# Moving the block-diagonal spread of the normalised nodes (xb into xbm) from the Pool engine to the Scalar engine

A Trainium2 kernel in raw Bass, reviewed for correctness before it was run.

## The reference

~~~python
import numpy as np
import jax
import jax.numpy as jnp
def _softmax(x, axis=-1):
    return jax.nn.softmax(x, axis=axis)
def _gelu(x):
    return jax.nn.gelu(x, approximate=True)
def _silu(x):
    return jax.nn.silu(x)
def _sigmoid(x):
    return jax.nn.sigmoid(x)
def _layernorm(x, axis=-1, eps=1e-05):
    m = jnp.mean(x, axis=axis, keepdims=True)
    v = jnp.var(x, axis=axis, keepdims=True)
    return (x - m) / jnp.sqrt(v + eps)
def _scatter_add(tgt, idx, src, axis=0):
    return tgt.at[idx].add(src)
def _segment_sum(src, seg, n):
    return jax.ops.segment_sum(src, seg, n)
kernel_name = 'mk_conv_seq_d2_conv_nchw96_r4_8a7427'
def setup_inputs(seed: int=0):
    np.random.seed(seed)
    _w = jnp.asarray
    def _rec_inputs():
        import jax
        import jax.numpy as jnp
        _gk = jax.random.key(seed)
        x = 7.572e-06 + 1 * jax.random.normal(jax.random.fold_in(_gk, 1), (32, 24, 56, 56), jnp.float32)
        return x
    x = _rec_inputs()
    def _L0_conv_setup():
        import jax, jax.numpy as jnp
        import numpy as np
        LN_EPS = 1e-05
        key = jax.random.key(seed)
        ks = jax.random.split(key, 8)
        dim, B, H, W = (24, 32, 56, 56)
        return {'x': jax.random.normal(ks[0], (B, dim, H, W), jnp.float32), 'conv_w': jax.random.normal(ks[1], (dim, 1, 7, 7), jnp.float32) * 0.05, 'conv_b': jax.random.normal(ks[2], (dim,), jnp.float32) * 0.05, 'ln_g': jnp.ones((dim,), jnp.float32), 'ln_b': jnp.zeros((dim,), jnp.float32), 'w1': jax.random.normal(ks[3], (dim, 4 * dim), jnp.float32) * 0.05, 'b1': jax.random.normal(ks[4], (4 * dim,), jnp.float32) * 0.05, 'w2': jax.random.normal(ks[5], (4 * dim, dim), jnp.float32) * 0.05, 'b2': jax.random.normal(ks[6], (dim,), jnp.float32) * 0.05, 'layer_scale': jnp.ones((dim, 1, 1), jnp.float32)}
    _L0_conv_all = _L0_conv_setup()
    _L0_conv_in = {k: v for k, v in _L0_conv_all.items() if k in ('conv_w', 'conv_b', 'ln_g', 'ln_b', 'w1', 'b1', 'w2', 'b2', 'layer_scale')}
    del _L0_conv_all
    def _L1_conv_setup():
        import jax, jax.numpy as jnp
        import numpy as np
        WS = 8
        K = 9
        BN_EPS = 1e-05
        def conv1x1(x, w, b):
            return jnp.einsum('bchw,oc->bohw', x, w) + b[None, :, None, None]
        def affine(x, s, t):
            return x * s[None, :, None, None] + t[None, :, None, None]
        def window_partition(x, ws):
            B, C, H, W = x.shape
            x = x.reshape(B, C, H // ws, ws, W // ws, ws)
            x = x.transpose(0, 2, 4, 1, 3, 5)
            return x.reshape(-1, C, ws, ws)
        def window_reverse(win, ws, B, H, W):
            C = win.shape[1]
            x = win.reshape(B, H // ws, W // ws, C, ws, ws)
            x = x.transpose(0, 3, 1, 4, 2, 5)
            return x.reshape(B, C, H, W)
        def knn_idx(nodes, k):
            nrm = jnp.maximum(jnp.linalg.norm(nodes, axis=-1, keepdims=True), 1e-12)
            xn = nodes / nrm
            sq = jnp.sum(xn * xn, axis=-1, keepdims=True)
            dist = sq - 2.0 * jnp.einsum('bnc,bmc->bnm', xn, xn) + sq.transpose(0, 2, 1)
            _, idx = jax.lax.top_k(-dist, k)
            return idx
        key = jax.random.key(seed)
        ks = jax.random.split(key, 16)
        B, C, H, W = (16, 24, 16, 16)
        O = 2 * C
        def bn(k1, k2, n):
            g = 1.0 + 0.1 * jax.random.normal(k1, (n,), jnp.float32)
            b = 0.1 * jax.random.normal(k2, (n,), jnp.float32)
            return (g, b)
        x = jax.random.normal(ks[0], (B, C, H, W), jnp.float32)
        fc1_w = 0.05 * jax.random.normal(ks[1], (C, C), jnp.float32)
        fc1_b = 0.02 * jax.random.normal(ks[2], (C,), jnp.float32)
        fc1_s, fc1_t = bn(ks[3], ks[4], C)
        ew = 0.05 * jax.random.normal(ks[5], (O, 2 * C), jnp.float32)
        eb = 0.02 * jax.random.normal(ks[6], (O,), jnp.float32)
        es, et = bn(ks[7], ks[8], O)
        fc2_w = 0.05 * jax.random.normal(ks[9], (C, O), jnp.float32)
        fc2_b = 0.02 * jax.random.normal(ks[10], (C,), jnp.float32)
        fc2_s, fc2_t = bn(ks[11], ks[12], C)
        return {'x': x, 'fc1_w': fc1_w, 'fc1_b': fc1_b, 'fc1_s': fc1_s, 'fc1_t': fc1_t, 'ew': ew, 'eb': eb, 'es': es, 'et': et, 'fc2_w': fc2_w, 'fc2_b': fc2_b, 'fc2_s': fc2_s, 'fc2_t': fc2_t}
    _L1_conv_all = _L1_conv_setup()
    _L1_conv_in = {k: v for k, v in _L1_conv_all.items() if k in ('fc1_w', 'fc1_b', 'fc1_s', 'fc1_t', 'ew', 'eb', 'es', 'et', 'fc2_w', 'fc2_b', 'fc2_s', 'fc2_t')}
    del _L1_conv_all
    return {'x': x, 'L0_conv_conv_w': _L0_conv_in['conv_w'], 'L0_conv_conv_b': _L0_conv_in['conv_b'], 'L0_conv_ln_g': _L0_conv_in['ln_g'], 'L0_conv_ln_b': _L0_conv_in['ln_b'], 'L0_conv_w1': _L0_conv_in['w1'], 'L0_conv_b1': _L0_conv_in['b1'], 'L0_conv_w2': _L0_conv_in['w2'], 'L0_conv_b2': _L0_conv_in['b2'], 'L0_conv_layer_scale': _L0_conv_in['layer_scale'], 'L1_conv_fc1_w': _L1_conv_in['fc1_w'], 'L1_conv_fc1_b': _L1_conv_in['fc1_b'], 'L1_conv_fc1_s': _L1_conv_in['fc1_s'], 'L1_conv_fc1_t': _L1_conv_in['fc1_t'], 'L1_conv_ew': _L1_conv_in['ew'], 'L1_conv_eb': _L1_conv_in['eb'], 'L1_conv_es': _L1_conv_in['es'], 'L1_conv_et': _L1_conv_in['et'], 'L1_conv_fc2_w': _L1_conv_in['fc2_w'], 'L1_conv_fc2_b': _L1_conv_in['fc2_b'], 'L1_conv_fc2_s': _L1_conv_in['fc2_s'], 'L1_conv_fc2_t': _L1_conv_in['fc2_t']}
def reference(x, L0_conv_conv_w, L0_conv_conv_b, L0_conv_ln_g, L0_conv_ln_b, L0_conv_w1, L0_conv_b1, L0_conv_w2, L0_conv_b2, L0_conv_layer_scale, L1_conv_fc1_w, L1_conv_fc1_b, L1_conv_fc1_s, L1_conv_fc1_t, L1_conv_ew, L1_conv_eb, L1_conv_es, L1_conv_et, L1_conv_fc2_w, L1_conv_fc2_b, L1_conv_fc2_s, L1_conv_fc2_t):
    import jax
    import jax.numpy as jnp
    def _L0_conv_ref(x, conv_w, conv_b, ln_g, ln_b, w1, b1, w2, b2, layer_scale):
        import jax, jax.numpy as jnp
        import numpy as np
        LN_EPS = 1e-05
        dim = x.shape[1]
        h = jax.lax.conv_general_dilated(x, conv_w, window_strides=(1, 1), padding=((3, 3), (3, 3)), dimension_numbers=('NCHW', 'OIHW', 'NCHW'), feature_group_count=dim)
        h = h + conv_b[None, :, None, None]
        h = jnp.transpose(h, (0, 2, 3, 1))
        mu = jnp.mean(h, axis=-1, keepdims=True)
        var = jnp.var(h, axis=-1, keepdims=True)
        h = (h - mu) * jax.lax.rsqrt(var + LN_EPS) * ln_g + ln_b
        h = jax.nn.gelu(jnp.einsum('bhwc,cf->bhwf', h, w1) + b1, approximate=False)
        h = jnp.einsum('bhwf,fc->bhwc', h, w2) + b2
        h = jnp.transpose(h, (0, 3, 1, 2)) * layer_scale[None]
        return h + x
    def _L1_conv_ref(x, fc1_w, fc1_b, fc1_s, fc1_t, ew, eb, es, et, fc2_w, fc2_b, fc2_s, fc2_t):
        import jax, jax.numpy as jnp
        import numpy as np
        WS = 8
        K = 9
        BN_EPS = 1e-05
        def conv1x1(x, w, b):
            return jnp.einsum('bchw,oc->bohw', x, w) + b[None, :, None, None]
        def affine(x, s, t):
            return x * s[None, :, None, None] + t[None, :, None, None]
        def window_partition(x, ws):
            B, C, H, W = x.shape
            x = x.reshape(B, C, H // ws, ws, W // ws, ws)
            x = x.transpose(0, 2, 4, 1, 3, 5)
            return x.reshape(-1, C, ws, ws)
        def window_reverse(win, ws, B, H, W):
            C = win.shape[1]
            x = win.reshape(B, H // ws, W // ws, C, ws, ws)
            x = x.transpose(0, 3, 1, 4, 2, 5)
            return x.reshape(B, C, H, W)
        def knn_idx(nodes, k):
            nrm = jnp.maximum(jnp.linalg.norm(nodes, axis=-1, keepdims=True), 1e-12)
            xn = nodes / nrm
            sq = jnp.sum(xn * xn, axis=-1, keepdims=True)
            dist = sq - 2.0 * jnp.einsum('bnc,bmc->bnm', xn, xn) + sq.transpose(0, 2, 1)
            _, idx = jax.lax.top_k(-dist, k)
            return idx
        B, C, H, W = x.shape
        tmp = x
        y = affine(conv1x1(x, fc1_w, fc1_b), fc1_s, fc1_t)
        win = window_partition(y, WS)
        Bw = win.shape[0]
        nodes = win.reshape(Bw, C, WS * WS).transpose(0, 2, 1)
        idx = jax.lax.stop_gradient(knn_idx(nodes, K))
        x_j = jax.vmap(lambda n, i: n[i])(nodes, idx)
        x_i = nodes[:, :, None, :]
        feat = jnp.concatenate([jnp.broadcast_to(x_i, x_j.shape), x_j - x_i], axis=-1)
        h = jnp.einsum('bnkc,oc->bnko', feat, ew) + eb
        h = h * es + et
        h = jax.nn.gelu(h, approximate=False)
        h = jnp.max(h, axis=2)
        O = h.shape[-1]
        win_out = h.transpose(0, 2, 1).reshape(Bw, O, WS, WS)
        y = window_reverse(win_out, WS, B, H, W)
        y = affine(conv1x1(y, fc2_w, fc2_b), fc2_s, fc2_t)
        return y + tmp
    def _gn(v, G=32, eps=1e-05):
        B_, C_, H_, W_ = v.shape
        g = v.reshape(B_, G, C_ // G, H_, W_)
        m = jnp.mean(g, axis=(2, 3, 4), keepdims=True)
        s = jnp.var(g, axis=(2, 3, 4), keepdims=True)
        return ((g - m) / jnp.sqrt(s + eps)).reshape(v.shape)
    def _ln_c(v, eps=1e-06):
        m = jnp.mean(v, axis=1, keepdims=True)
        s = jnp.var(v, axis=1, keepdims=True)
        return (v - m) / jnp.sqrt(s + eps)
    def _ln_t(v, eps=1e-05):
        m = jnp.mean(v, axis=-1, keepdims=True)
        s = jnp.var(v, axis=-1, keepdims=True)
        return (v - m) / jnp.sqrt(s + eps)
    def _to_tokens(v):
        B_, C_, H_, W_ = v.shape
        return v.reshape(B_, C_, H_ * W_).transpose(0, 2, 1)
    def _from_tokens(t, like):
        B_, C_, H_, W_ = like.shape
        return t.transpose(0, 2, 1).reshape(B_, C_, H_, W_)
    x = _L0_conv_ref(x, L0_conv_conv_w, L0_conv_conv_b, L0_conv_ln_g, L0_conv_ln_b, L0_conv_w1, L0_conv_b1, L0_conv_w2, L0_conv_b2, L0_conv_layer_scale)
    x = _L1_conv_ref(x, L1_conv_fc1_w, L1_conv_fc1_b, L1_conv_fc1_s, L1_conv_fc1_t, L1_conv_ew, L1_conv_eb, L1_conv_es, L1_conv_et, L1_conv_fc2_w, L1_conv_fc2_b, L1_conv_fc2_s, L1_conv_fc2_t)
    return x
_drawn_inputs = setup_inputs
def setup_inputs(seed=0):
    import zlib
    import numpy as np
    out = dict(_drawn_inputs(seed))
    spreads = {'L0_conv_ln_g': (1.0, 0.6), 'L0_conv_ln_b': (0.0, 0.8), 'L0_conv_layer_scale': (1.0, 0.6)}
    factors = {'L0_conv_conv_b': 6.103,
     'L0_conv_b1': 4.429,
     'L1_conv_fc1_w': 3.466,
     'L1_conv_fc1_b': 8.0,
     'L1_conv_fc1_s': 8.0,
     'L1_conv_fc1_t': 8.0,
     'L1_conv_ew': 3.184,
     'L1_conv_eb': 27.186,
     'L1_conv_es': 8.0,
     'L1_conv_et': 28.544,
     'L1_conv_fc2_s': 8.0,
     'L1_conv_fc2_b': 63.76,
     'L1_conv_fc2_t': 64.0}
    for name, (base, spread) in spreads.items():
        noise = np.random.default_rng([zlib.crc32(name.encode()), seed]).standard_normal(out[name].shape)
        drawn = base * np.exp(spread * noise) if base else spread * noise
        out[name] = jnp.asarray(drawn.astype(out[name].dtype))
    for name, factor in factors.items():
        out[name] = (out[name] * factor).astype(out[name].dtype)
    return out
~~~

## The kernel before

This version failed with a data race:

~~~text
RaceCondition: Serialization hazard (Pool instruction with Q7 core 2 reading SBUF partitions 32-47 then Pool instruction with Q7 core 0 reading SBUF partitions 32-47): the earlier instruction is Pool instruction #135 and engine Pool is only synchronized with Pool instructions through #134 when the current instruction issues; two Q7 cores both reading, or both writing, the same 16 SBUF partitions at the same time can corrupt data and hang the Pool engine (seen on trn2 hardware). Make the Pool engine wait for the earlier instruction's completion before it issues the current one.
Earlier instruction:
I-891 :  PL TensorTensor wait:S[g_geg_done]>=3 out=[dt.float32@hq_set:[[512, 96], [1, 512]]] in=[dt.float32@red9_set:[[512, 96], [1, 512]], dt.float32@qs_set+256:[[512, 96], [0, 2], [1, 256]]] op=AluOpType.add  update:S[g_addq_done]++1
Current instruction:
I-893 :  PL TensorCopy out=[dt.float32@xbm_set+233024:[[7168, 32], [256, 14], [1, 64]]] in=[dt.float32@xb_set+28672:[[896, 32], [1, 896]]] 
~~~

Parts that the change does not touch are left out, as marked.

~~~python
import concourse.bass as bass
import concourse.mybir as mybir
from contextlib import ExitStack
B, C, HW = 32, 24, 56
F = 4 * C
O = 2 * C
KS = 7
PAD = KS // 2
WS = 8
NN = WS * WS
NB = 8
IMG = HW * HW
CHAN = C * IMG
G = 4
Q = B // (2 * G)
SR = WS
L = SR * HW
NS = HW // SR
NI = Q * NS
NSTEP = 2 * NI
WX = HW // WS
NU = NI * WX
CP = C // 2
ZL = 2 * HW - 1
NEG = -1.0e30
TAKEN = 1.0e30
COLS = {}
# ... lines 28 to 37 left out
NCOL = _at
def build(nc, x, zfilt, params, out):
    F32, BF = mybir.dt.float32, mybir.dt.bfloat16
    ALU, ACT = mybir.AluOpType, mybir.ActivationFunctionType
    ctx = ExitStack()
    with ctx:
        def sb(name, shape, dt=F32):
            return ctx.enter_context(nc.sbuf_tensor(name, shape, dt))
        def sem(name):
            return ctx.enter_context(nc.semaphore(name))
        def at_least(eng, s, count):
            if isinstance(count, int) and count <= 0:
                return
            eng.wait_ge(s, count)
        conv_d = nc.dram_tensor("conv_d", (C, HW, B, HW), F32, kind="Internal").ap()
        x1_d = nc.dram_tensor("x1_d", (NI, G, 2 * C, L), F32, kind="Internal").ap()
# ... lines 54 to 57 left out
        KC = 2 * HW
# ... lines 59 to 61 left out
        NBUF = 4
# ... lines 63 to 90 left out
        xa = sb("xa", [128, 2, 2, L])
        xb = sb("xb", [128, 2, L])
        xbm = sb("xbm", [128, 2, 2, WX, G, NN])
        sq2 = sb("sq2", [128, 2, L])
        nv = sb("nv", [128, 2, L])
# ... lines 96 to 109 left out
        bank = ctx.enter_context(nc.psum_tensor("bank", [128, 8, 512], F32))
# ... lines 111 to 122 left out
        for name in ("fc1_mm", "y_done", "ysq_done", "norm_mm", "nv_done", "rn_done", "xa_done", "xasq_done", "half_mm",
                     "xb_done", "xbm_done", "dist_mm", "p_mm", "hi_done", "res1_mm", "mid_done", "res2_mm", "lo_done", "t8_done",
                     "rep_done", "mask_done", "mt_mm", "mts_done", "slot_mm", "slot_done", "onehot_done", "gat_mm",
                     "red_done", "self_mm", "node_done", "q_done", "addq_done",
# ... lines 127 to 131 left out
        CH = 4
        CL = B // CH * HW
        block = ctx.enter_context(nc.Block())
        @block.sync
        def _(sp):
            sp.dma_start(par[:, :], params).then_inc(par_in, 16)
            sp.wait_ge(zeroed, 1)
            def load_pair(cp, b):
                for k in range(2):
                    sp.dma_start(xrow[b][k * HW:(k + 1) * HW, :, PAD:PAD + HW],
                                 x[:, 2 * cp + k, :, :].rearrange("b h w -> h b w")).then_inc(conv_in[b], 16)
                    src = zfilt[2 * cp + k, :, 0:HW]
                    band = bass.AP(tensor=src.tensor, offset=src.offset, ap=[[1, HW], [ZL, KS], [1, HW]])
                    sp.dma_start(toep[b][k * HW:(k + 1) * HW, :, k * HW:(k + 1) * HW], band
                                 ).then_inc(conv_in[b], 16)
            def store_pair(cp, b, n):
                sp.wait_ge(conv_evac_a, 2 * (n + 1))
                sp.wait_ge(conv_evac_v, 2 * (n + 1))
                sp.dma_start(conv_d[bass.ds(2 * cp, 2), :, :, :].rearrange("c h b w -> (c h) (b w)"), cvo[b][:, :]
                             ).then_inc(conv_out[b], 16)
            load_pair(0, 0)
            load_pair(1, 1)
            with sp.Fori(0, CP // 2 - 1) as j:
                for b in range(2):
                    sp.wait_ge(conv_mm, 2 * j + b + 1)
                    load_pair(2 * j + b + 2, b)
                    store_pair(2 * j + b, b, 2 * j + b)
            for b in range(2):
                store_pair(CP - 2 + b, b, CP - 2 + b)
            for b in range(2):
                sp.wait_ge(conv_out[b], 16 * (CP // 2))
            sp.wait_ge(zeroed, 2)
            def load_step(m, r):
                i, u = m // 2, r % 2
                q, st = i // NS, i % NS
                at_least(sp, ctr_d, m - NBUF + 1)
                for g in range(G):
                    sp.dma_start(ht[32 * g:32 * g + C, r, :].rearrange("p (h w) -> p h w", w=HW),
                                 conv_d[:, bass.ds((NS - 1) * SR - SR * st, SR), 8 * q + 2 * g + u, :]).then_inc(h_in[r], 16)
                at_least(sp, x1_dn, m - NBUF + 1)
                for g in range(G):
                    sp.dma_start(xt[32 * g:32 * g + C, r, :],
                                 x[8 * q + 2 * g + u, :, bass.ts(st, SR), :].rearrange("c h w -> c (h w)")
                                 ).then_inc(x_in[r], 16)
            def store_step(m, r):
                i, u = m // 2, r % 2
                sp.wait_ge(x1_dn, m + 1)
                for g in range(G):
                    sp.dma_start(x1_d[i, g, u * C:(u + 1) * C, :], x1o[32 * g:32 * g + C, r, :]).then_inc(x1_out[r], 16)
            for r in range(NBUF):
                load_step(r, r)
            with sp.Fori(0, NSTEP // NBUF - 1) as j:
                for r in range(NBUF):
                    store_step(NBUF * j + r, r)
                    load_step_m = NBUF * j + (NBUF + r)
                    load_step(load_step_m, r)
            for r in range(NBUF):
                store_step(NSTEP - NBUF + r, r)
            for r in range(NBUF):
                sp.wait_ge(x1_out[r], 16 * G * (NSTEP // NBUF))
            def load_iter(i, b):
                at_least(sp, s["fc1_mm"], 2 * (i - 1))
                for g in range(G):
                    sp.dma_start(x1t[32 * g:32 * g + C, b, :, :],
                                 x1_d[i, g, :, :].rearrange("(u c) l -> c u l", u=2)).then_inc(x1t_in[b], 16)
            def load_res(i, b):
                at_least(sp, s["fin_done"], 2 * (i - 1))
                for h in range(2):
                    sp.dma_start(x1r[64 * h:64 * h + 2 * C, b, :, :],
                                 x1_d[i, h:G:2, :, :].rearrange("g p l -> p g l")).then_inc(x1r_in[b], 16)
            def store_iter(i, b):
                q, st = i // NS, i % NS
                sp.wait_ge(s["fin_done"], 2 * (i + 1))
                for h in range(2):
                    for gp in range(2):
                        dst = out[bass.ds(8 * q + 4 * gp + 2 * h, 2), :, bass.ts(st, SR), :]
                        sp.dma_start(dst.rearrange("b c h w -> (b c) (h w)"), outs[64 * h:64 * h + 2 * C, b, gp, :]
                                     ).then_inc(final_out[b], 16)
            for b in range(2):
                load_iter(b, b)
                load_res(b, b)
            with sp.Fori(0, NI // 2 - 1) as j:
                for b in range(2):
                    load_iter(2 * j + (b + 2), b)
                    store_iter(2 * j + b, b)
                    load_res(2 * j + (b + 2), b)
            for b in range(2):
                store_iter(NI - 2 + b, b)
            for b in range(2):
                sp.wait_ge(final_out[b], 64 * (NI // 2))
        @block.gpsimd
        def _(pool):
            for b in range(2):
                nc.gpsimd.memset(toep[b][:, :, :], 0.0)
                last = nc.gpsimd.memset(xrow[b][:, :, :], 0.0)
            last.then_inc(zeroed, 1)
            nc.gpsimd.memset(mhalf[:, :], -0.5).then_inc(mhalf_set, 1)
            for t in (ht, xt):
                last = nc.gpsimd.memset(t[:, :, :], 0.0)
            last.then_inc(zeroed, 1)
            nc.gpsimd.memset(xbm[:, :, :, :, :, :], 0.0)
            nc.gpsimd.memset(pb[:, :, :, :, :], 0.0).then_inc(zeroed, 1)
            pool.wait_ge(mhalf_set, 1)
            with pool.Fori(0, NSTEP) as m:
                pool.wait_ge(ve_d, m + 1)
                pool.wait_ge(hn_d, m)
                nc.gpsimd.tensor_tensor(rs[:, :], ve[:, :], mhalf[:, 0:L], ALU.pow).then_inc(pow_d, 1)
            def inv_norm(i):
                pool.wait_ge(s["nv_done"], 2 * (i + 1))
                at_least(pool, s["xa_done"], i)
                nc.gpsimd.tensor_tensor(rn[:, :, :], nv[:, :, :], mhalf[:, :].rearrange("p (u l) -> p u l", u=2),
                                        ALU.pow).then_inc(s["rn_done"], 1)
            def wait_xb(i):
                pool.wait_ge(s["xb_done"], 2 * (i + 1))
                at_least(pool, s["dist_mm"], WX * (i - 1))
            def spread_xb(i, b):
                for g in range(G):
                    last = nc.gpsimd.tensor_copy(xbm[32 * g:32 * g + 32, b, :, :, g, :],
                                                 xb[32 * g:32 * g + 32, :, :].rearrange("p u (w i) -> p u w i", w=WX))
                last.then_inc(s["xbm_done"], 1)
            def add_q(n, k):
                pool.wait_ge(s["q_done"], n + 1)
                pool.wait_ge(s["node_done"], n + 1)
                at_least(pool, s["geg_done"], n)
                nc.gpsimd.tensor_tensor(hq[:, :, :, :].rearrange("p h g i -> p h (g i)"),
                                        red9[:, :, :, :].rearrange("p h g i -> p h (g i)"),
                                        qs[:, k, :, :].rearrange("p g i -> p (g i)").unsqueeze(1).broadcast_to(
                                            [2 * O, 2, G * NN]), ALU.add).then_inc(s["addq_done"], 1)
            def pool_slot(n, i, r, add=True, pre=True):
                if pre and r % WX == 4:
                    wait_xb(i + 1)
                if add:
                    add_q(n - 1, (r + 1) % 2)
                if pre and r % WX == 1:
                    inv_norm(i + 1)
                if pre and r % WX == 4:
                    spread_xb(i + 1, (r // WX + 1) % 2)
            inv_norm(0)
            wait_xb(0)
            spread_xb(0, 0)
            for r in range(2 * WX):
                pool_slot(r, r // WX, r, add=r > 0)
            with pool.Fori(1, NI // 2 - 1) as j:
                for r in range(2 * WX):
                    pool_slot(2 * WX * j + r, 2 * j + r // WX, r)
            for r in range(2 * WX):
                pool_slot(NU - 2 * WX + r, NI - 2 + r // WX, r, pre=r < WX)
            add_q(NU - 1, 1)
        @block.scalar
        def _(act):
            act.wait_ge(par_in, 16)
            with act.Fori(0, CP // 2) as j:
                for b in range(2):
                    act.wait_ge(conv_mm, 2 * j + b + 1)
                    act.wait_ge(conv_out[b], 16 * j)
                    for ch in range(2):
                        nc.scalar.activation(cvo[b][:, ch * CL:(ch + 1) * CL], bank[0:KC, 4 * b + ch, 0:CL], ACT.Identity,
                                             bias=P("conv_b")[0:KC, bass.ds(2 * j + b, 1)], scale=1.0
                                             ).then_inc(conv_evac_a, 1)
            def square(m, r):
                act.wait_ge(ctr_d, m + 1)
                nc.scalar.activation(sq[:, :], bank[:, r % 2, 0:L], ACT.Square).then_inc(sq_d, 1)
            def gelu(m, r):
                for t in range(3):
                    act.wait_ge(mm1_d, 3 * m + (t + 1))
                    nc.scalar.activation(gl[:, t, :], bank[:, 3 + t, 0:L], ACT.Gelu, bias=b1s[:, t:t + 1], scale=1.0
                                         ).then_inc(gelu_d, 1)
            act.wait_ge(ready, 1)
            act.wait_ge(zeroed, 3)
            square(0, 0)
            with act.Fori(0, NSTEP // 2 - 1) as j:
                for r in range(2):
                    square(2 * j + (r + 1), r + 1)
                    gelu(2 * j + r, r)
            square(NSTEP - 1, 1)
            gelu(NSTEP - 2, 0)
            gelu(NSTEP - 1, 1)
            def make_y(i, b):
                for u in range(2):
                    act.wait_ge(s["fc1_mm"], 2 * i + (u + 1))
                    nc.scalar.activation(yb[:, b, :, u, :], bank[:, 6 + u, 0:L].rearrange("p (w i) -> p w i", w=WX), ACT.Identity, bias=c1[:, 0:1],
                                         scale=P("s1")).then_inc(s["y_done"], 1)
                act.wait_ge(s["y_done"], 2 * (i + 1))
                nc.scalar.activation(sq2[:, :, :].rearrange("p u (w i) -> p u w i", w=WX),
                                     yb[:, b, :, :, :].rearrange("p w u i -> p u w i"), ACT.Square).then_inc(s["ysq_done"], 1)
            def square_xa(i, b):
                act.wait_ge(s["xa_done"], i + 1)
                act.wait_ge(s["norm_mm"], 2 * (i + 1))
                nc.scalar.activation(sq2[:, :, :], xa[:, b, :, :], ACT.Square).then_inc(s["xasq_done"], 1)
            def split(n, k, part, waits, done):
                act.wait_ge(waits, n + 1)
                src = bank[:, 3, 0:G * O].rearrange("p (g o) -> p g o", g=G)
                for u in range(2):
                    last = nc.scalar.copy(pb[64 * u:64 * u + 64, k, part, :, u * O:(u + 1) * O],
                                          src[64 * u:64 * u + 64, :, :])
                last.then_inc(done, 1)
            def act_slot(n, i, r, gather=True, add=True, ahead1=True, pre=True):
                wx, b = r % WX, r // WX
                if ahead1:
                    split(n + 1, (r + 1) % 2, 0, s["p_mm"], s["hi_done"])
                if ahead1:
                    split(n + 1, (r + 1) % 2, 1, s["res1_mm"], s["mid_done"])
                if ahead1:
                    act.wait_ge(s["mt_mm"], n + 2)
                    nc.scalar.copy(mts[:, :], bank[:, 4, 0:G * NN]).then_inc(s["mts_done"], 1)
                    split(n + 1, (r + 1) % 2, 2, s["res2_mm"], s["lo_done"])
                if ahead1:
                    act.wait_ge(s["slot_mm"], n + 2)
                    nc.scalar.copy(slot[:, (r + 1) % 2, :, :].rearrange("p g i -> p (g i)"),
                                   bank[:, 4, G * NN:2 * G * NN]).then_inc(s["slot_done"], 1)
                if gather:
                    act.wait_ge(s["self_mm"], n + 1)
                    at_least(act, s["addq_done"], n - 1)
                    nc.scalar.copy(qs[:, r % 2, :, :].rearrange("p g i -> p (g i)"), bank[0:2 * O, 5, G * NN:2 * G * NN]
                                   ).then_inc(s["q_done"], 1)
                if add:
                    act.wait_ge(s["addq_done"], n)
                    at_least(act, s["og_done"], n - 1)
                    nc.scalar.activation(gg[:, :, :, :], hq[:, :, :, :], ACT.Gelu, bias=gb[0:2 * O, 0:1], scale=1.0
                                         ).then_inc(s["geg_done"], 1)
                if pre and wx == 0:
                    make_y(i + 1, (b + 1) % 2)
                if pre and wx == 2:
                    square_xa(i + 1, (b + 1) % 2)
            make_y(0, 0)
            square_xa(0, 0)
            act_slot(-1, -1, 13, gather=False, add=False, pre=False)
            for r in range(2 * WX):
                act_slot(r, r // WX, r, add=r > 0)
            with act.Fori(1, NI // 2 - 1) as j:
                for r in range(2 * WX):
                    act_slot(2 * WX * j + r, 2 * j + r // WX, r)
            for r in range(2 * WX):
                n = NU - 2 * WX + r
                act_slot(n, NI - 2 + r // WX, r, ahead1=n + 1 < NU, pre=r < WX)
            act_slot(NU, NI, 0, gather=False, ahead1=False, pre=False)
        @block.vector
        def _(dve):
            dve.wait_ge(par_in, 16)
            with dve.Fori(0, CP // 2) as j:
                for b in range(2):
                    dve.wait_ge(conv_mm, 2 * j + b + 1)
                    dve.wait_ge(conv_out[b], 16 * j)
                    for ch in range(2, 4):
                        nc.vector.tensor_scalar(cvo[b][:, ch * CL:(ch + 1) * CL], bank[0:KC, 4 * b + ch, 0:CL],
                                                P("conv_b")[0:KC, bass.ds(2 * j + b, 1)], None, ALU.add
                                                ).then_inc(conv_evac_v, 1)
            dve.wait_ge(lnb_dot, 1)
            nc.vector.tensor_tensor(b1s[:, :], bank[:, 6, 0:3], P("b1"), ALU.add)
            nc.vector.tensor_scalar(w1g[:, :, :].rearrange("p t m -> p (t m)"), P("w1"), P("ln_g"), None, ALU.mult)
            for t in range(3):
                nc.vector.tensor_tensor(w2s[:, t, :], P("w2")[:, 128 * t:128 * t + 128], P("ls_row"), ALU.mult)
            nc.vector.tensor_tensor(b2s[:, :], P("b2"), P("ls"), ALU.mult)
            nc.vector.scalar_tensor_tensor(c1[:, :], P("b1f"), P("s1"), P("t1"), ALU.mult, ALU.add)
            nc.vector.tensor_tensor(wp[:, :].rearrange("p (g o) -> p g o", g=G), P("wb").rearrange("p (g o) -> p g o", g=G),
                                    P("es_row").unsqueeze(1).broadcast_to([128, G, O]), ALU.mult)
            wqf = wq[:, :, :, :].rearrange("p g u m -> p (g u m)")
            nc.vector.tensor_tensor(wqf, P("wa_q"), P("wb_q"), ALU.subtract).then_inc(s["rep_done"], 1)
            dve.wait_ge(s["rep_done"], 1)
            wqv = wq[:, :, :, :].rearrange("p g u (v o) -> p (g u v) o", v=2)
            nc.vector.tensor_tensor(wqv, wqv, P("es_row").unsqueeze(1).broadcast_to([128, 4 * G, O]), ALU.mult)
            nc.vector.scalar_tensor_tensor(gb[:, :], P("eb"), P("es"), P("et"), ALU.mult, ALU.add)
            nc.vector.tensor_tensor(f2[:, :], P("fc2"), P("s2_row"), ALU.mult)
            nc.vector.scalar_tensor_tensor(c2[:, :], P("b2f"), P("s2"), P("t2"), ALU.mult, ALU.add)
            nc.vector.tensor_copy(identb[:, :], P("ident"))
            nc.vector.tensor_scalar(nidentb[:, :], P("ident"), -1.0, None, ALU.mult)
            nc.vector.tensor_copy(prefb[:, :], P("prefix"))
            nc.vector.tensor_copy(negb[:, :, :], P("negi").unsqueeze(1).broadcast_to([128, G, NN]))
            nc.vector.tensor_copy(i2b[:, :], P("i2")).then_inc(ready, 1)
            dve.wait_ge(ready, 1)
            dve.wait_ge(zeroed, 2)
            def add_eps(m):
                dve.wait_ge(var_d, m + 1)
                at_least(dve, pow_d, m)
                nc.vector.tensor_scalar(ve[:, :], bank[:, 2, 0:L], 1e-5, None, ALU.add).then_inc(ve_d, 1)
            def normalise(m, r):
                dve.wait_ge(pow_d, m + 1)
                at_least(dve, mm1_d, 3 * (m - 1))
                nc.vector.tensor_tensor(hn[:, r % 2, :], bank[:, r % 2, 0:L], rs[:, :], ALU.mult).then_inc(hn_d, 1)
            def residual(m, r, old):
                dve.wait_ge(mm2_d, m + 1)
                dve.wait_ge(x_in[r % NBUF], 16 * G * (old + 1))
                at_least(dve, x1_out[r % NBUF], 16 * G * old)
                nc.vector.scalar_tensor_tensor(x1o[:, r % NBUF, :], bank[:, 6 + r % 2, 0:L], b2s[:, 0:1],
                                               xt[:, r % NBUF, :], ALU.add, ALU.add).then_inc(x1_dn, 1)
            add_eps(0)
            normalise(0, 0)
            add_eps(1)
            normalise(1, 1)
            for m in range(1, NBUF):
                residual(m - 1, m - 1, 0)
                add_eps(m + 1)
                normalise(m + 1, m + 1)
            with dve.Fori(1, NSTEP // NBUF - 1) as j:
                for r in range(NBUF):
                    residual(NBUF * j + (r - 1), (r - 1) % NBUF, j - (1 if r == 0 else 0))
                    add_eps(NBUF * j + (r + 1))
                    normalise(NBUF * j + (r + 1), r + 1)
            for r in range(NBUF):
                m = NSTEP - NBUF + r
                residual(m - 1, (m - 1) % NBUF, (m - 1) // NBUF)
                if m + 1 < NSTEP:
                    add_eps(m + 1)
                    normalise(m + 1, m + 1)
            residual(NSTEP - 1, NBUF - 1, NSTEP // NBUF - 1)
            def norms(i):
                for u in range(2):
                    dve.wait_ge(s["norm_mm"], 2 * i + (u + 1))
                    at_least(dve, s["rn_done"], i)
                    nc.vector.tensor_scalar(nv[:, u, :], bank[:, 6 + u, 0:L], 1e-24, None, ALU.max
                                            ).then_inc(s["nv_done"], 1)
            def scale_y(i, b):
                dve.wait_ge(s["rn_done"], i + 1)
                nc.vector.tensor_tensor(xa[:, b, :, :].rearrange("p u (w i) -> p u w i", w=WX),
                                        yb[:, b, :, :, :].rearrange("p w u i -> p u w i"),
                                        rn[:, :, :].rearrange("p u (w i) -> p u w i", w=WX), ALU.mult).then_inc(s["xa_done"], 1)
            def make_xb(i, b):
                for u in range(2):
                    dve.wait_ge(s["half_mm"], 2 * i + (u + 1))
                    dve.wait_ge(s["xa_done"], i + 1)
                    at_least(dve, s["xbm_done"], i)
                    nc.vector.scalar_tensor_tensor(xb[:, u, :], xa[:, b, u, :], P("maskc"), bank[:, 6 + u, 0:L],
                                                   ALU.mult, ALU.add).then_inc(s["xb_done"], 1)
            def dist_of(t):
                return bank[:, 2, t * NN:(t + 1) * NN]
            def top8(k):
                for t in range(G):
                    nc.vector.max(t8[:, G * k + t, :], dist_of(t)).then_inc(s["t8_done"], 1)
            def mark8(n, k):
                for t in range(G):
                    nc.vector.match_replace(wsel[:, t, :], t8[:, G * k + t, :], dist_of(t), TAKEN
                                            ).then_inc(s["rep_done"], 1)
# ... lines 464 to 473 left out
            def with_self(n, k):
# ... lines 475 to 477 left out
                for h, op in enumerate((ALU.max, ALU.min)):
                    last = nc.vector.tensor_tensor(red9[:, h, :, :].rearrange("p g i -> p (g i)"),
                                                   red[:, k, h, :, :].rearrange("p g i -> p (g i)"),
                                                   bank[0:2 * O, 5, 0:G * NN], op)
                last.then_inc(s["node_done"], 1)
            def best(n, i, wx, b, first):
                dve.wait_ge(s["geg_done"], n + 1)
                if wx == 0 and not first:
                    dve.wait_ge(s["fc2_mm"], G * (i - 1))
                nc.vector.tensor_tensor(og[:, b, :, :, wx, :],
                                        gg[:, 0, :, :].rearrange("p g (r c) -> p g r c", c=WS),
                                        gg[:, 1, :, :].rearrange("p g (r c) -> p g r c", c=WS), ALU.max
                                        ).then_inc(s["og_done"], 1)
            def make_onehot(n, k):
                dve.wait_ge(s["slot_done"], n + 1)
                at_least(dve, s["gat_mm"], G * (n - 1))
                for t in range(NB):
                    last = nc.vector.tensor_scalar(onehot[:, k, :, t, :], slot[:, k, :, :], float(t + 1 - 99), None,
                                                   ALU.is_equal)
                last.then_inc(s["onehot_done"], 1)
            def final_sum(i, b, old):
                for gp in range(2):
# ... lines 500 to 503 left out
                    nc.vector.scalar_tensor_tensor(outs[:, b, gp, :], bank[:, 6 + gp, 0:L], c2[:, 0:1], x1r[:, b, gp, :],
                                                   ALU.add, ALU.add).then_inc(s["fin_done"], 1)
            def dve_slot(n, i, j, r, gather=True, ahead1=True, ahead2=True, pre=True, post=True, first=False):
                wx, b = r % WX, r // WX
                if gather and not (first and r < 2):
                    best(n - 2, i, (wx - 2) % WX, ((r - 2) % (2 * WX)) // WX, first)
                if gather:
                    reduce(n, r % 2, 0)
                    if not (first and r == 0):
                        with_self(n - 1, (r + 1) % 2)
                    reduce(n, r % 2, 1)
                    reduce(n, r % 2, 2)
                if ahead2:
                    if not gather:
                        dve.wait_ge(s["dist_mm"], n + 3)
                    top8(r % 2)
                    dve.wait_ge(s["t8_done"], G * (n + 3))
# ... lines 521 to 524 left out
                if ahead1:
                    make_onehot(n + 1, (r + 1) % 2)
                if pre and wx == 1:
                    norms(i + 1)
                    scale_y(i + 1, (b + 1) % 2)
                if post and wx == 2:
                    final_sum(i - 1, (b + 1) % 2, j - 1 + b)
                if pre and wx == 3:
                    make_xb(i + 1, (b + 1) % 2)
            norms(0)
            scale_y(0, 0)
            make_xb(0, 0)
            dve_slot(-2, -1, -1, 12, gather=False, ahead1=False, pre=False, post=False)
            dve_slot(-1, -1, -1, 13, gather=False, pre=False, post=False)
            for r in range(2 * WX):
                dve_slot(r, r // WX, 0, r, post=r >= WX + 2, first=True)
# ... lines 541 to 543 left out
            for r in range(2 * WX):
                n = NU - 2 * WX + r
                dve_slot(n, NI - 2 + r // WX, NI // 2 - 1, r, ahead1=n + 1 < NU, ahead2=n + 2 < NU, pre=r < WX)
            with_self(NU - 1, 1)
            for n in (NU - 2, NU - 1):
# ... lines 549 to 551 left out
        def _(pe):
            mm = nc.tensor.matmul
            def conv_pair(j, b):
# ... lines 555 to 557 left out
                for dw in range(KS):
                    for ch in range(CH):
                        last = mm(bank[0:KC, 4 * b + ch, 0:CL].rearrange("p (b w) -> p b w", w=HW),
                                  toep[b][:, dw, :], xrow[b][:, 8 * ch:8 * ch + 8, dw:dw + HW],
                                  start=dw == 0, stop=dw == KS - 1)
                last.then_inc(conv_mm, 1)
            for b in range(2):
                conv_pair(0, b)
# ... lines 566 to 571 left out
            for t in range(3):
                last = mm(bank[:, 6, t:t + 1], P("w1")[:, 128 * t:128 * t + 128], P("ln_b"), start=True, stop=True)
            last.then_inc(lnb_dot, 1)
            pe.wait_ge(ready, 1)
            pe.wait_ge(zeroed, 2)
# ... lines 577 to 590 left out
            def contract(m, r):
                at_least(pe, x1_dn, m - 1)
                for t in range(3):
                    pe.wait_ge(gelu_d, 3 * m + (t + 1))
                    last = mm(bank[:, 6 + r % 2, 0:L], w2s[:, t, :], gl[:, t, :], start=t == 0, stop=t == 2)
                last.then_inc(mm2_d, 1)
            centre(0, 0, 0)
            variance(0)
# ... lines 599 to 620 left out
            def fc1(i, b, old):
                for u in range(2):
                    if u == 0:
                        pe.wait_ge(x1t_in[b], 64 * (old + 1))
                    at_least(pe, s["xb_done"], 2 * i)
                    mm(bank[:, 6 + u, 0:L].rearrange("p (w r c) -> p w r c", w=WX, c=WS), P("fc1"),
                       x1t[:, b, u, :].rearrange("p (r w c) -> p w r c", w=WX, c=WS), start=True, stop=True).then_inc(s["fc1_mm"], 1)
# ... lines 628 to 636 left out
            def fc2(i, b):
                pe.wait_ge(s["og_done"], WX * (i + 1))
                pe.wait_ge(s["nv_done"], 2 * min(i + 3, NI) if isinstance(i, int) else 2 * (i + 3))
                for g in range(G):
                    mm(bank[64 * (g % 2):64 * (g % 2) + 64, 6 + g // 2, 0:L], f2[0:2 * O, :],
                       og[:, b, g, :, :, :].rearrange("p r w c -> p (r w c)"), start=True, stop=True
                       ).then_inc(s["fc2_mm"], 1)
            def dist(n, i, b, wx):
                pe.wait_ge(s["xbm_done"], i + 1)
                at_least(pe, s["rep_done"], G * n + 1 if not isinstance(n, int) or n > 0 else 0)
                mm(bank[:, 2, 0:G * NN], identb[:, :], negb[:, :, :].rearrange("p g i -> p (g i)"), start=True,
                   stop=False, skip_group_check=True)
                for h in range(2):
                    for u in range(2):
                        dst = bank[64 * h:64 * h + 64, 2, 0:G * NN].rearrange("p (g u j) -> p u g j", g=2, u=2)
                        last = mm(dst[:, u, :, :], xa[:, b, u, wx * NN:(wx + 1) * NN], xbm[:, b, u, wx, h:G:2, :],
                                  start=False, stop=True, skip_group_check=True)
                last.then_inc(s["dist_mm"], 1)
            def project(n, i, b, wx):
                pe.wait_ge(s["y_done"], 2 * (i + 1))
                at_least(pe, s["lo_done"], n)
                both = yb[:, b, wx, :, :].rearrange("p u i -> p (u i)")
                mm(bank[:, 3, 0:G * O], both, wp[:, :], start=True, stop=False, skip_group_check=True
                   ).then_inc(s["p_mm"], 1)
            def subtract(n, k, part, waits, done):
                pe.wait_ge(waits, n + 1)
                for u in range(2):
                    last = mm(bank[:, 3, 0:G * O].rearrange("p (g o) -> p g o", g=G), nidentb[:, :],
                              pb[:, k, part, :, u * O:(u + 1) * O], start=False, stop=part == 1 and u == 1,
                              skip_group_check=True)
                last.then_inc(done, 1)
            def transpose(n, k):
                pe.wait_ge(s["mask_done"], n + 1)
                at_least(pe, s["slot_done"], n)
                for gp in range(2):
                    last = mm(bank[:, 4, 128 * gp:128 * gp + 128],
                              msk[:, k, 2 * gp:2 * gp + 2, :].rearrange("p u j -> p (u j)"), identb[:, :],
                              start=True, stop=True)
                last.then_inc(s["mt_mm"], 1)
            def ranks(n):
                pe.wait_ge(s["mts_done"], n + 1)
                mm(bank[:, 4, 256:512], prefb[:, :], mts[:, :], start=True, stop=True).then_inc(s["slot_mm"], 1)
            def gather(n, k, g):
# ... lines 680 to 683 left out
                for part in range(3):
                    last = mm(bank[0:2 * O, g % 2, :], pb[:, k, part, g, :],
                              onehot[:, k, g, :, :].rearrange("p k i -> p (k i)"), start=part == 0, stop=part == 2)
                last.then_inc(s["gat_mm"], 1)
            def self_and_q(n, k, b, wx):
                at_least(pe, s["node_done"], n)
                at_least(pe, s["q_done"], n)
                for g in range(G):
# ... lines 692 to 694 left out
                    for u in range(2):
                        last = mm(bank[0:2 * O, 5, (G + g) * NN:(G + g + 1) * NN], wq[:, g, u, :],
                                  yb[:, b, wx, u, :], start=u == 0, stop=u == 1)
                last.then_inc(s["self_mm"], 1)
            def pe_slot(n, i, j, r, gath=True, ahead1=True, ahead2=True, pre=True, post=True):
                wx, b, k = r % WX, r // WX, r % 2
                r1, r2 = (r + 1) % (2 * WX), (r + 2) % (2 * WX)
                if gath:
                    gather(n, k, 0)
                if ahead1:
                    project(n + 1, i + (wx + 1) // WX, r1 // WX, r1 % WX)
                if gath:
                    gather(n, k, 1)
                if ahead1:
                    subtract(n + 1, 1 - k, 0, s["hi_done"], s["res1_mm"])
                if ahead2:
                    dist(n + 2, i + (wx + 2) // WX, r2 // WX, r2 % WX)
                if gath:
                    gather(n, k, 2)
# ... lines 714 to 720 left out
                if gath:
                    self_and_q(n, k, b, wx)
                if pre and wx == 0:
                    fc1(i + 1, (b + 1) % 2, j + b)
                if pre and wx == 1:
                    norm(i + 1)
                if post and wx == 2:
                    fc2(i - 1, (b + 1) % 2)
                if pre and wx == 3:
                    halfsq(i + 1)
            fc1(0, 0, 0)
            norm(0)
            halfsq(0)
            pe_slot(-2, -1, -1, 12, gath=False, ahead1=False, pre=False, post=False)
            pe_slot(-1, -1, -1, 13, gath=False, pre=False, post=False)
            for r in range(2 * WX):
                pe_slot(r, r // WX, 0, r, post=r >= WX)
# ... lines 738 to 740 left out
            for r in range(2 * WX):
                n = NU - 2 * WX + r
                pe_slot(n, NI - 2 + r // WX, NI // 2 - 1, r, ahead1=n + 1 < NU, ahead2=n + 2 < NU, pre=r < WX)
            fc2(NI - 1, 1)
def kernel(**inputs):
# ... lines 746 to 805 left out
    args = [nc.dram_tensor("in_" + n, v.shape, mb.dt.float32, kind="ExternalInput").ap() for n, v in arrays.items()]
    args.append(nc.dram_tensor("out0", (B, C, HW, HW), mb.dt.float32, kind="ExternalOutput").ap())
# ... lines 808 to 811 left out
~~~

## The change

The distance matmuls need `xb` laid out block-diagonally over the four image groups in `xbm`, which takes four 32-partition copies per iteration. These copies ran on Pool and tripped the rule about Q7 cores touching the same partitions without a wait. The change issues them from the Scalar engine with the same semaphores and the same place in the schedule: after the prologue's `square_xa(0, 0)` and at the end of every slot with `pre` and `wx == 4`. In its slots Pool keeps only the power operation for the inverse norms and the `add_q` additions.

~~~diff
--- before.py
+++ after.py
@@ -240,16 +240,8 @@
                 pool.wait_ge(s["nv_done"], 2 * (i + 1))
                 at_least(pool, s["xa_done"], i)
                 nc.gpsimd.tensor_tensor(rn[:, :, :], nv[:, :, :], mhalf[:, :].rearrange("p (u l) -> p u l", u=2),
                                         ALU.pow).then_inc(s["rn_done"], 1)
-            def wait_xb(i):
-                pool.wait_ge(s["xb_done"], 2 * (i + 1))
-                at_least(pool, s["dist_mm"], WX * (i - 1))
-            def spread_xb(i, b):
-                for g in range(G):
-                    last = nc.gpsimd.tensor_copy(xbm[32 * g:32 * g + 32, b, :, :, g, :],
-                                                 xb[32 * g:32 * g + 32, :, :].rearrange("p u (w i) -> p u w i", w=WX))
-                last.then_inc(s["xbm_done"], 1)
             def add_q(n, k):
                 pool.wait_ge(s["q_done"], n + 1)
                 pool.wait_ge(s["node_done"], n + 1)
                 at_least(pool, s["geg_done"], n)
@@ -257,19 +249,13 @@
                                         red9[:, :, :, :].rearrange("p h g i -> p h (g i)"),
                                         qs[:, k, :, :].rearrange("p g i -> p (g i)").unsqueeze(1).broadcast_to(
                                             [2 * O, 2, G * NN]), ALU.add).then_inc(s["addq_done"], 1)
             def pool_slot(n, i, r, add=True, pre=True):
-                if pre and r % WX == 4:
-                    wait_xb(i + 1)
                 if add:
                     add_q(n - 1, (r + 1) % 2)
                 if pre and r % WX == 1:
                     inv_norm(i + 1)
-                if pre and r % WX == 4:
-                    spread_xb(i + 1, (r // WX + 1) % 2)
             inv_norm(0)
-            wait_xb(0)
-            spread_xb(0, 0)
             for r in range(2 * WX):
                 pool_slot(r, r // WX, r, add=r > 0)
             with pool.Fori(1, NI // 2 - 1) as j:
                 for r in range(2 * WX):
@@ -317,8 +303,15 @@
             def square_xa(i, b):
                 act.wait_ge(s["xa_done"], i + 1)
                 act.wait_ge(s["norm_mm"], 2 * (i + 1))
                 nc.scalar.activation(sq2[:, :, :], xa[:, b, :, :], ACT.Square).then_inc(s["xasq_done"], 1)
+            def spread_xb(i, b):
+                act.wait_ge(s["xb_done"], 2 * (i + 1))
+                at_least(act, s["dist_mm"], WX * (i - 1))
+                for g in range(G):
+                    last = nc.scalar.copy(xbm[32 * g:32 * g + 32, b, :, :, g, :],
+                                          xb[32 * g:32 * g + 32, :, :].rearrange("p u (w i) -> p u w i", w=WX))
+                last.then_inc(s["xbm_done"], 1)
             def split(n, k, part, waits, done):
                 act.wait_ge(waits, n + 1)
                 src = bank[:, 3, 0:G * O].rearrange("p (g o) -> p g o", g=G)
                 for u in range(2):
@@ -352,10 +345,13 @@
                 if pre and wx == 0:
                     make_y(i + 1, (b + 1) % 2)
                 if pre and wx == 2:
                     square_xa(i + 1, (b + 1) % 2)
+                if pre and wx == 4:
+                    spread_xb(i + 1, (b + 1) % 2)
             make_y(0, 0)
             square_xa(0, 0)
+            spread_xb(0, 0)
             act_slot(-1, -1, 13, gather=False, add=False, pre=False)
             for r in range(2 * WX):
                 act_slot(r, r // WX, r, add=r > 0)
             with act.Fori(1, NI // 2 - 1) as j:
~~~

## The check

The check is the build for the chip, then a run in the instruction-level simulator with its race detector on. The run must end, and the outputs must be finite and agree with the reference within bounds. The ways it can end:

A. it passes
B. a data race: two accesses to the same memory (SBUF, PSUM or DRAM) that nothing orders, a PSUM bank conflict among them
C. a semaphore race: a wait that different increments can meet, or an increment or clear that is not ordered with a wait and can change what the wait sees
D. deadlock or hang: instructions wait on each other for ever, whether the build finds the cycle, the simulator stops, or the run times out
E. NaN or inf turns up in an output or on the way
F. wrong values: finite, but they differ from the reference by more than the check allows
G. a read of memory that was never written or still holds another tile's data, or an access out of bounds
H. the build refuses the kernel: no space, an operand or instruction that the hardware rules do not allow, or a check of the builder such as low-precision accumulation
I. the chip stops the program with an error

## The review, before the run

**The reported hazard.** The failing pair was `add_q`, which starts at partition 0, followed by a copy that starts at partition 32, so different Q7 cores read partitions 32-47. The remaining Pool work is the memsets, the two `pow` operations and `add_q`. Where their shapes are visible they all start at partition 0, so core k stays on the same 16 partitions. This class of hazard is closed.

**xbm, initial zeros.** Pool clears `xbm`, then `pb`, and only the second memset carries `then_inc(zeroed, 1)`, as the third increment. ACT now writes `xbm` from another engine. It passed `act.wait_ge(zeroed, 3)` before `square(0, 0)`, well before `spread_xb(0, 0)`. Each Q7 core runs in order, so completion of the `pb` memset covers the `xbm` memset.

**xbm, reuse.** Iteration i+1 overwrites the buffer of i-1. The call waits for `dist_mm >= WX * i`, and `dist` increments once per unit, so units 0 to 7i-1 are finished. That is exactly the end of iteration i-1. For i = 0 the count is 0 and the wait is skipped correctly.

**xbm, readers.** `dist` waits for `xbm_done >= i + 1`. Only the last of four ACT copies increments, and ACT is a strict FIFO. `split` already signals two copies this way, and that code ran before the old failure point. `xa` is covered through `xbm_done`, `xb_done` and the DVE's order.

**xb.** DVE writes both halves and raises `xb_done` twice per iteration. ACT waits for `2 * (i + 1)`. `make_xb(i)` waits for `xbm_done >= i` before overwriting. The single buffer is safe.

**Counts.** Spreads run once in the prologue, then at r = 4 and r = 11 for j = 0 to 12, and at r = 4 in the tail because of `pre=r < WX`. That is 1 + 26 + 1 = 28 = NI. The buffer argument `(b + 1) % 2` equals the old Pool expression.

**Deadlock, prologue.** ACT waits on `xb_done`. `make_xb(0, 0)` needs `half_mm`, and `halfsq(0)` depends on the square ACT has already issued. PE's first `dist(0)` then needs `xbm_done` 1. There is no cycle.

**Deadlock, steady state.** The spread ends ACT slot 4 and needs `make_xb` at the end of DVE slot 3. DVE slot 3 needs `slot_done` from the middle of ACT slot 3 and `half_mm` from PE slot 3, whose square is in ACT slot 2. The gelu in ACT slot 4 already waits for `addq_done`, hence for `with_self` in DVE slot 4, so `xb_done` is past by then. PE first needs the new `xbm` in slot 5, for `dist(n + 2)`. `onehot` and `project` there need ACT slot 4 work issued before the spread, and `hi_done` for `subtract` comes from ACT slot 5. All edges point forward.

**Pool's lost waits.** Removing `wait_xb` drops Pool's waits on `xb_done` and `dist_mm`. `rn` is still guarded by `xa_done`, `nv` by `rn_done`, `hq` by `geg_done` and `qs` by `addq_done`. For `xa`, the DVE's own distance work precedes its overwrite, as far as the shown part tells.

**Shapes and legality.** The output is [32, 14, 64] after merging and the input is 896 contiguous elements, both fp32, starting at 0, 32, 64 or 96. ACT may read and write SBUF, and 4-D activation operands are already used in `make_y`. No PSUM bank is touched.

**Numerics.** An fp32 copy computes in fp32 and should leave values unchanged, so neighbour selection should be as before. Copy is a filler function in every table set.

**Least trust.** The old run stopped in slot 4 of the first iteration, so `fc2`, `final_sum`, the looped slots and the tail were not reached in that run. Their visible counts agree, for example `fc2` waiting for `2 * min(i + 3, NI)` and og reuse on `G * (i - 1)`. Several waits lie in omitted lines.

Chances: A 84, B 6, C 1, D 3, E 1, F 3, G 1, H 1, I 0.

Forecast: A.

## The result

The version passed the check.

## Why

The pass covers the whole program. The earlier run had stopped at the hazard, so it says little about what comes after.

**The hazard that is gone.** The earlier instruction waited for `S[g_geg_done]>=3`, so it is `add_q(3)` in Pool slot 4. It reads 96 partitions from partition 0, so core 2 has 32-47. The other reads `xb_set+28672`, which is 32 rows of 896. It is the `g = 1` copy of `spread_xb(1, 1)`, where core 0 has 32-47. `wait_xb` stood before `add_q`, so nothing between the two made Pool wait. The change takes the copies off Pool. The visible two-input Pool work all starts at partition 0. Putting `wait_xb` after `add_q` would not have ordered the pair: `add_q(3)` waits for `with_self(3)` in DVE slot 4, which stands after the `make_xb` that raises `xb_done`, so that wait would already be met. A wait on `addq_done` there would have ordered it.

**Writing `xbm`.** Pool's zeros must land first, because the distance matmul contracts over all partitions and relies on zeros outside the diagonal blocks. `act.wait_ge(zeroed, 3)` orders them. For iteration i+1, `at_least(act, s["dist_mm"], WX * (i - 1))` evaluates to 7i, so every unit of iteration i-1 has been read. With `WX * (i - 2)` this wait alone would no longer cover iteration i-1. The `self_mm` wait earlier in the same ACT slot also covers it, since PE raises `self_mm` after `dist(n + 2)` in its order.

**Reading `xbm` and reusing `xb`.** `dist` waits for `xbm_done >= i + 1`. ACT raises it once, on the fourth copy of its in-order queue. ACT waits for `2 * (i + 1)` on `xb_done`, so both halves are there. `make_xb(i)` waits for `xbm_done >= i` before it writes `xb` again. A wait for `2 * i + 1` would have let the prologue's spread read the second half too early; in slot 4 the gelu's wait also covers both halves.

**The count.** NI is 28. There is one spread in the prologue, two in each of the unrolled block and the 12 loop trips, and one in the tail under `pre=r < WX`. That makes 1 + 26 + 1 = 28.

**The place in the ACT slot.** Slot 4 is sound in both directions.
- The gelu ahead of the spread waits for `addq_done` n. That needs `with_self(n - 1)` in DVE slot 4, which stands after `make_xb` in DVE slot 3. So `xb_done` is already reached.
- PE first wants the new buffer in slot 5, where `(wx + 2) // WX` becomes 1.

An earlier placement, at the end of ACT slot 2, would hang. On ACT the spread would come before the `slot` copy of slot 3. On DVE `make_onehot` comes before `make_xb` in slot 3. ACT would wait for `xb_done`, and DVE would wait for a `slot_done` that ACT issues only later.

A placement at the end of slot 5 would hang too, if `transpose` stands after `dist` in PE slot 5, as the printed order of `pe_slot` suggests. ACT would wait for `mt_mm` before its spread, and PE would wait in `dist` for that spread. Neither placement was run.

**Pool's dropped waits.** The old `wait_xb` in slot 4 of iteration i proved `dist_mm >= 7i`. The next overwrite of `xa` replaces iteration i's data and needs 7(i+1). The dropped wait was never its guard.

Printed lines guard `xa`: in the slot of `scale_y`, `best(n - 2)` first waits for `geg_done`, which follows `addq_done`, `q_done` and `self_mm` of unit n-2, and PE issues that `self_and_q` after `dist(n)`. The pass does not show how much time ACT spends on the copies.

## On a chip

No run on a chip is shown. The Trainium skill's page "ScalarE: Activation LUTs" says that each function is a table fitted to an error budget, so the Gelu results on silicon may differ slightly from the reference's. The Pool hazard is called "seen on trn2 hardware" by the tool message, and this version no longer issues the pair it named.

## The review in hindsight

The forecast was right. The deciding step was the two-sided check of the spread's place: `xb_done` is past by ACT slot 4 because gelu waits for `addq_done`, and PE needs the buffer only in slot 5. With the 28 spreads counted and the wait of `WX * i` worked out, this closed the deadlock and reuse doubts from printed lines.

One point was left softer than the code required. On Pool's lost waits the review wrote that "the DVE's own distance work precedes its overwrite, as far as the shown part tells". The printed code settles the narrower question of whether the change lost anything. The removed wait reached only 7i where the overwrite of `xa` needs 7(i+1), so it had not been the guard. Working that number out would have separated a risk made by the change from one that was there before.

It also rightly noted that the earlier run ended in slot 4 of the first iteration, so the looped slots and the tail had no earlier run behind them.

## What to carry to other kernels

When work moves to another engine, check its place in the new engine's order from both sides: what it waits for must not depend on later work of that engine, and its consumer must not be needed by work placed ahead of it. Then check what the old engine's removed waits had guarded, with the numbers they reached. On Pool, instructions whose reads, or whose writes, start at different partitions need a wait for the earlier one's completion or an explicit drain between them when those ranges overlap, since the tool counts cores from each one's start partition. The Trainium skill's "GPSIMD Engine Reference" likewise says that consecutive Pool instructions are no barrier between cores.
